# A change to a kernel

A Trainium2 kernel in raw Bass. Each change is traced through the code before it is run; then its result is given, and at the end why.

## The inputs

From the reference program:

~~~python
kernel_name = 'mk_adj_preln_d1_adj_r2_330335'
_drawn_inputs = setup_inputs
def setup_inputs(seed: int=0):
    np.random.seed(seed)
    _w = jnp.asarray
    def _rec_inputs():
        import jax
        import jax.numpy as jnp
        _gk = jax.random.key(seed)
        x = -0.003407 + 1.001 * jax.random.normal(jax.random.fold_in(_gk, 1), (64, 128, 128), jnp.float32)
        _a = jax.random.bernoulli(jax.random.fold_in(_gk, 2), 0.015625, (64, 128, 128))
        _a = jnp.logical_or(_a, jnp.swapaxes(_a, -1, -2))
        _a = jnp.logical_or(_a, jnp.eye(128, dtype=bool))
        _af = _a.astype(jnp.float32)
        _af = _af * jax.random.uniform(jax.random.fold_in(_gk, 3), (64, 128, 128), jnp.float32, 0.05, 1)
        adj = _af
        return (x, adj)
    x, adj = _rec_inputs()
    def _L0_gnn_setup():
        import jax, jax.numpy as jnp
        import numpy as np
        B, S, H, HID = (1, 512, 128, 128)
        LN_EPS = 1e-05
        def _layernorm(y, gamma, beta):
            mu = jnp.mean(y, axis=-1, keepdims=True)
            var = jnp.mean(jnp.square(y - mu), axis=-1, keepdims=True)
            return (y - mu) * jax.lax.rsqrt(var + LN_EPS) * gamma + beta
        key = jax.random.key(seed)
        ks = jax.random.split(key, 8)
        x = jax.random.normal(ks[0], (B, S, H), dtype=jnp.float32)
        adj = jax.random.uniform(ks[1], (B, S, S), dtype=jnp.float32)
        W1 = jax.random.normal(ks[2], (2 * H, HID), dtype=jnp.float32) / np.sqrt(2 * H)
        b1 = jnp.zeros((HID,), dtype=jnp.float32)
        W2 = jax.random.normal(ks[3], (HID, HID), dtype=jnp.float32) / np.sqrt(HID)
        b2 = jnp.zeros((HID,), dtype=jnp.float32)
        gamma = jnp.ones((HID,), dtype=jnp.float32)
        beta = jnp.zeros((HID,), dtype=jnp.float32)
        return {'x': x, 'adj': adj, 'W1': W1, 'b1': b1, 'W2': W2, 'b2': b2, 'gamma': gamma, 'beta': beta}
    _L0_gnn_all = _L0_gnn_setup()
    _L0_gnn_in = {k: v for k, v in _L0_gnn_all.items() if k in ('W1', 'b1', 'W2', 'b2', 'gamma', 'beta')}
    del _L0_gnn_all
    return {'x': x, 'adj': adj, 'L0_gnn_W1': _L0_gnn_in['W1'], 'L0_gnn_b1': _L0_gnn_in['b1'], 'L0_gnn_W2': _L0_gnn_in['W2'], 'L0_gnn_b2': _L0_gnn_in['b2'], 'L0_gnn_gamma': _L0_gnn_in['gamma'], 'L0_gnn_beta': _L0_gnn_in['beta']}
def setup_inputs(seed=0):
    import zlib
    import numpy as np
    out = dict(_drawn_inputs(seed))
    spreads = {'L0_gnn_b1': (0.0, 0.1),
     'L0_gnn_b2': (0.0, 0.1),
     'L0_gnn_gamma': (1.0, 0.2),
     'L0_gnn_beta': (0.0, 0.1)}
    factors = {}
    for name, (base, spread) in spreads.items():
        noise = np.random.default_rng([zlib.crc32(name.encode()), seed]).standard_normal(out[name].shape)
        drawn = base * np.exp(spread * noise) if base else spread * noise
        out[name] = jnp.asarray(drawn.astype(out[name].dtype))
    for name, factor in factors.items():
        out[name] = (out[name] * factor).astype(out[name].dtype)
    return out
~~~

## The kernel

This version passes the check below.

~~~python
import concourse.bass as bass
from concourse import mybir
from contextlib import ExitStack
def gnn_layer(nc, x, adj, w1, b1, w2, b2, gamma, beta, out):
    F32, F32R, F16, BF16, I32 = (mybir.dt.float32, mybir.dt.float32r, mybir.dt.float16,
                                 mybir.dt.bfloat16, mybir.dt.int32)
    ALU, ACT, AX = mybir.AluOpType, mybir.ActivationFunctionType, mybir.AxisListType
    BATCHES, NODES, FEAT = x.shape
    P = 128
    CHUNKS = 6
    EDGES = CHUNKS * P
    HALF = EDGES // 2
    WINDOWS = -(-NODES * NODES // EDGES)
    GB = 4
    GROUPS = BATCHES // GB
    BODY = 2 * GB
    HEAD = 2 * GB
    LOOPED = BATCHES - HEAD - BODY
    EPS = 1e-05
    assert NODES == P and FEAT == P and LOOPED % BODY == 0
    x_d = x.rearrange("b n f -> n b f")
    adj_d = adj.rearrange("b n m -> n b m")
    out_d = out.rearrange("b n f -> n b f")
    ctx = ExitStack()
    with ctx:
        def sb(name, shape, dt=F32):
            return ctx.enter_context(nc.sbuf_tensor(name, shape, dt))
        def pb(name, shape, dt=F32):
            return ctx.enter_context(nc.psum_tensor(name, shape, dt))
        def sem(name):
            return ctx.enter_context(nc.semaphore(name))
        ident = sb("ident", [P, P])
        before = sb("before", [P, P], BF16)
        upto = sb("upto", [P, P], BF16)
        minus_half = sb("minus_half", [P, CHUNKS])
        eps_x = sb("eps_x", [P, GB])
        eps_z = sb("eps_z", [P, CHUNKS])
        tri = sb("tri", [P, P])
        ones = sb("ones", [P, P], BF16)
        ones_f = sb("ones_f", [P, P])
        position_f = sb("position_f", [P, EDGES])
        position = sb("position", [P, EDGES], F16)
        number = sb("number", [P, EDGES], F16)
        number_col = sb("number_col", [P, CHUNKS])
        restart = sb("restart", [P, GB * P], BF16)
        w1_sb = sb("w1_sb", [P, 2 * P])
        b1_col = sb("b1_col", [P, 1])
        w2_in = sb("w2_in", [P, P])
        w2_c = sb("w2_c", [P, P])
        b2_all = sb("b2_all", [P, P])
        b2_c = sb("b2_c", [P, P])
        b2_part = sb("b2_part", [P, 3, P], BF16)
        b2_rest = sb("b2_rest", [P, 2, P])
        b2_rows = sb("b2_rows", [P, 3, P], BF16)
        b2_k = sb("b2_k", [P, P], BF16)
        mean_w = sb("mean_w", [P, 2])
        gamma_all = sb("gamma_all", [P, P])
        gamma_s = sb("gamma_s", [P, P])
        beta_all = sb("beta_all", [P, P])
        window = sb("window", [P, 1])
        most = sb("most", [P, GB])
        most_1 = sb("most_1", [P, 1])
        most_i = sb("most_i", [P, 1], I32)
        x_g = [sb(f"x_g{i}", [P, GB, P]) for i in range(2)]
        adj_g = [sb(f"adj_g{i}", [P, GB, P]) for i in range(2)]
        res_g = [sb(f"res_g{i}", [P, GB, P]) for i in range(2)]
        out_g = [sb(f"out_g{i}", [P, GB, P]) for i in range(2)]
        edge_g = [sb(f"edge_g{i}", [P, GB * P], BF16) for i in range(2)]
        rank_g = [sb(f"rank_g{i}", [P, GB * P]) for i in range(2)]
        count_g = sb("count_g", [P, GB], BF16)
        bound_g = [sb(f"bound_g{i}", [P, 2 * GB]) for i in range(2)]
        stats_g = sb("stats_g", [P, GB, 6])
        mv_g = [sb(f"mv_g{i}", [P, GB, 2]) for i in range(2)]
        rstd_g = [sb(f"rstd_g{i}", [P, GB]) for i in range(2)]
        degree_g = [sb(f"degree_g{i}", [P, GB]) for i in range(2)]
        r = sb("r", [P, P])
        rT = sb("rT", [P, P])
        numbers = [sb(f"numbers{i}", [P, P], F32R) for i in range(2)]
        past = sb("past", [P, EDGES], F16)
        src_hot = [sb(f"src_hot{i}", [P, EDGES], F32R) for i in range(2)]
        dst_hot = sb("dst_hot", [P, EDGES], F32R)
        proj_hi = [sb(f"proj_hi{i}", [P, 2 * P], F32R) for i in range(2)]
        proj_lo = [sb(f"proj_lo{i}", [P, 2 * P], F32R) for i in range(2)]
        table = [sb(f"table{i}", [P, 4 * P], F32R) for i in range(2)]
        hidden = sb("hidden", [P, EDGES])
        z_sb = [sb(f"z_sb{i}", [P, EDGES]) for i in range(2)]
        square = sb("square", [P, EDGES])
        sumsq = sb("sumsq", [P, CHUNKS])
        rstd = sb("rstd", [P, CHUNKS])
        own = sb("own", [P, EDGES], BF16)
        weight = [sb(f"weight{i}", [P, EDGES]) for i in range(4)]
        scaled = [sb(f"scaled{i}", [P, P]) for i in range(2)]
        xvar = sb("xvar", [P, GB])
        var = sb("var", [P, CHUNKS])
        beta_x = sb("beta_x", [P, P])
        bankA = pb("bankA", [P, 2, 512])
        bankZ = pb("bankZ", [P, 2, 512])
        bankW = pb("bankW", [P, CHUNKS, 2 * P])
        bankH = pb("bankH", [P, 512])
        edges_ps = bankA[:, :, 0:HALF]
        z_ps = bankZ[:, :, 0:HALF]
        out_ps = bankH[:, 0:P]
        bound_ps = bankH[:, 2 * P:2 * P + 2 * GB]
        xT_ps = bankH[:, 0:P]
        proj_ps = bankH[:, 0:2 * P]
        adjT_ps = bankH[:, 2 * P:3 * P]
        numT_ps = bankH[:, 3 * P:4 * P]
        def halves(t):
            return t.rearrange("p (a n) -> p a n", a=2)
        def chunk(t, k):
            return t[:, k * P:(k + 1) * P]
        def z_chunk(k):
            return bankZ[:, k // 3, (k % 3) * P:(k % 3 + 1) * P]
        r_done = sem("r_done")
        xT_done = sem("xT_done")
        rT_done = sem("rT_done")
        hi_done = sem("hi_done")
        lo_done = sem("lo_done")
        numbers_done = sem("numbers_done")
        past_done = sem("past_done")
        src_done = sem("src_done")
        tableT_done = sem("tableT_done")
        table_done = sem("table_done")
        adj_lo_done = sem("adj_lo_done")
        found_done = sem("found_done")
        dst_done = sem("dst_done")
        pre_done = sem("pre_done")
        hidden_done = sem("hidden_done")
        z_done = sem("z_done")
        sumsq_done = sem("sumsq_done")
        z_sb_done = sem("z_sb_done")
        var_done = sem("var_done")
        rstd_done = sem("rstd_done")
        rows_done = sem("rows_done")
        own_done = sem("own_done")
        weight_done = sem("weight_done")
        sum_done = sem("sum_done")
        scaled_done = sem("scaled_done")
        beta_done = sem("beta_done")
        base_done = sem("base_done")
        out_done = sem("out_done")
        edge_done = sem("edge_done")
        rank_done = sem("rank_done")
        count_done = sem("count_done")
        boundmm_done = sem("boundmm_done")
        bound_done = sem("bound_done")
        stats_done = sem("stats_done")
        mean_done = sem("mean_done")
        xvar_done = sem("xvar_done")
        xrstd_done = sem("xrstd_done")
        degree_done = sem("degree_done")
        x_in = [sem(f"x_in{i}") for i in range(2)]
        adj_in = [sem(f"adj_in{i}") for i in range(2)]
        res_in = [sem(f"res_in{i}") for i in range(2)]
        stored = [sem(f"stored{i}") for i in range(2)]
        params_in = sem("params_in")
        pool_set = sem("pool_set")
        const_set = sem("const_set")
        window_set = sem("window_set")
        flag_step = sem("flag_step")
        flag_set = sem("flag_set")
        block = ctx.enter_context(nc.Block())
        def reach(eng, s, value):
            if not isinstance(value, int) or value > 0:
                eng.wait_ge(s, value)
        def sweep(eng, step, done):
            for c in range(-3, HEAD):
                step(0, done, c, lambda b: 0 <= b < BATCHES)
            with eng.Fori(0, LOOPED - BODY + 1, BODY) as m:
                for c in range(HEAD, HEAD + BODY):
                    step(m, m + done, c, lambda b: True)
            for c in range(HEAD + LOOPED, BATCHES + GB):
                step(0, done, c, lambda b: 0 <= b < BATCHES)
        def sweeps(eng, make):
            sweep(eng, make(True), 0)
            if make.__name__ == "vector_steps":
                make.flag()
            eng.wait_ge(flag_set, 1)
            edges = eng.value_load(most_i[P - 1:P, 0:1], min_val=0, max_val=NODES * NODES)
            with eng.If(edges > EDGES):
                with eng.Fori(BATCHES, BATCHES * WINDOWS, BATCHES) as done:
                    if make.__name__ == "vector_steps":
                        make.advance(done)
                    sweep(eng, make(False), done)
        def groups_of(v, g):
            return (v // GB if isinstance(v, int) else v * 1 // GB) + g + 1
        def loads_of(v, g):
            return v * (16 // (2 * GB)) + 16 * (g // 2 + 1)
        @block.sync
        def _(sp):
            sp.dma_start(x_g[0][:, :, :], x_d[:, 0:GB, :]).then_inc(x_in[0], 16)
            sp.dma_start(adj_g[0][:, :, :], adj_d[:, 0:GB, :]).then_inc(adj_in[0], 16)
            for dst, src in ((w1_sb[:, 0:P], w1[0:P, :]), (w1_sb[:, P:2 * P], w1[P:2 * P, :]),
                             (b1_col[:, :], b1.rearrange("(k a) -> k a", a=1)), (w2_in[:, :], w2),
                             (b2_all[:, :], b2.partition_broadcast(P)),
                             (gamma_all[:, :], gamma.partition_broadcast(P)),
                             (beta_all[:, :], beta.partition_broadcast(P))):
                sp.dma_start(dst, src).then_inc(params_in, 16)
            def held(value):
                return value if isinstance(value, int) else sp.snap(value)
            def sync_steps(first):
                def step(m, v, c, live):
                    if c % GB == 3 and live(c - 4):
                        g = (c - 4) // GB
                        at = bass.ds(held(m + GB * g), GB)
                        sp.wait_ge(out_done, v + c - 4 + 1)
                        sp.dma_start(out_d[:, at, :], out_g[g % 2][:, :, :]).then_inc(stored[g % 2], 16)
                    g = c // GB + 1
                    if (c % GB == 0 or c == -3 and not first) and live(GB * g):
                        i = g % 2
                        at = bass.ds(held(m + GB * g), GB)
                        used = held(v + GB * (g - 1))
                        if not first:
                            used_out = held(v + GB * (g - 2) + GB)
                            last_store = held(loads_of(v, g) - 16 * GROUPS // 2)
                        if first:
                            reach(sp, base_done, used)
                        reach(sp, r_done, used)
                        reach(sp, tableT_done, used)
                        sp.dma_start(x_g[i][:, :, :], x_d[:, at, :]).then_inc(x_in[i], 16)
                        sp.dma_start(adj_g[i][:, :, :], adj_d[:, at, :]).then_inc(adj_in[i], 16)
                        if not first:
                            sp.wait_ge(stored[i], last_store)
                            sp.wait_ge(out_done, used_out)
                            sp.dma_start(res_g[i][:, :, :], out_d[:, at, :]).then_inc(res_in[i], 16)
                return step
            def all_stored(windows):
                for i in range(2):
                    sp.wait_ge(stored[i], 16 * (GROUPS // 2) * windows)
            sweep(sp, sync_steps(True), 0)
            all_stored(1)
            sp.wait_ge(flag_set, 1)
            edges = sp.value_load(most_i[P - 1:P, 0:1], min_val=0, max_val=NODES * NODES)
            with sp.If(edges > EDGES):
                with sp.Fori(BATCHES, BATCHES * WINDOWS, BATCHES) as done:
                    sweep(sp, sync_steps(False), done)
                all_stored(WINDOWS)
        @block.gpsimd
        def _(pool):
            pool.iota(position_f[:, :], [[1, EDGES]], base=0, channel_multiplier=0,
                      allow_small_or_imprecise_dtypes=True).then_inc(pool_set, 1)
            pool.iota(number_col[:, :], [[P, CHUNKS]], base=1, channel_multiplier=1,
                      allow_small_or_imprecise_dtypes=True).then_inc(pool_set, 1)
            pool.memset(ones_f[:, :], 1.0).then_inc(pool_set, 1)
            pool.memset(minus_half[:, :], -0.5).then_inc(pool_set, 1)
            pool.memset(eps_x[:, :], EPS).then_inc(pool_set, 1)
            pool.memset(eps_z[:, :], EPS * FEAT).then_inc(pool_set, 1)
            pool.wait_ge(pool_set, 6)
            for dst, op, base in ((ident, ALU.is_equal, 0), (tri, ALU.is_gt, 0)):
                pool.affine_select(out=dst[:, :], in_=ones_f[:, :], compare_op=op, fill=0.0, base=base,
                                   pattern=[[1, P]], channel_multiplier=-1).then_inc(pool_set, 1)
            def pool_steps(first):
                def step(m, v, c, live):
                    b = c
                    if live(b) and first:
                        g, k = b // GB, b % GB
                        pool.wait_ge(degree_done, (m // GB) + g + 1)
                        pool.wait_ge(x_in[g % 2], loads_of(v, g))
                        reach(pool, stored[g % 2], loads_of(v, g - 2))
                        reach(pool, base_done, v + b)
                        pool.tensor_tensor(beta_x[:, :], beta_all[:, :],
                                           degree_g[g % 2][:, k:k + 1].to_broadcast([P, P]),
                                           ALU.mult).then_inc(beta_done, 1)
                        pool.wait_ge(beta_done, v + b + 1)
                        pool.tensor_tensor(out_g[g % 2][:, k, :], x_g[g % 2][:, k, :], beta_x[:, :],
                                           ALU.add).then_inc(base_done, 1)
                    if live(c - 1):
                        b = c - 1
                        pool.wait_ge(sumsq_done, v + b + 1)
                        reach(pool, z_sb_done, v + b)
                        pool.tensor_tensor(var[:, :], sumsq[:, :], eps_z[:, :],
                                           ALU.add).then_inc(var_done, 1)
                        pool.wait_ge(var_done, v + b + 1)
                        pool.tensor_tensor(rstd[:, :], var[:, :], minus_half[:, :],
                                           ALU.pow).then_inc(rstd_done, 1)
                    b = c - 3
                    if live(b):
                        g, k = b // GB, b % GB
                        if first:
                            base = out_g[g % 2]
                            pool.wait_ge(base_done, v + b + 1)
                        else:
                            base = res_g[g % 2]
                            pool.wait_ge(res_in[g % 2], loads_of(v, g) - 16 * GROUPS // 2)
                            pool.wait_ge(stored[g % 2], loads_of(v, g - 2))
                        pool.wait_ge(scaled_done, v + b + 1)
                        pool.tensor_tensor(out_g[g % 2][:, k, :], base[:, k, :], scaled[b % 2][:, :],
                                           ALU.add).then_inc(out_done, 1)
                    if c % GB == 2 and live(c + 2):
                        g = (c + 2) // GB
                        pool.wait_ge(mean_done, groups_of(v, g))
                        reach(pool, xrstd_done, groups_of(v, g - 1))
                        pool.tensor_tensor(xvar[:, :], mv_g[g % 2][:, :, 1], eps_x[:, :],
                                           ALU.add).then_inc(xvar_done, 1)
                        pool.wait_ge(xvar_done, groups_of(v, g))
                        pool.tensor_tensor(rstd_g[g % 2][:, :], xvar[:, :], minus_half[:, 0:GB],
                                           ALU.pow).then_inc(xrstd_done, 1)
                return step
            sweeps(pool, pool_steps)
        @block.scalar
        def _(act):
            act.wait_ge(const_set, 1)
            def scalar_steps(first):
                def step(m, v, c, live):
                    if live(c + 1):
                        b = c + 1
                        act.wait_ge(xT_done, v + b + 1)
                        act.activation(rT[:, :], xT_ps, ACT.Copy).then_inc(rT_done, 1)
                    if live(c - 1):
                        b = c - 1
                        act.wait_ge(z_done, v + b + 1)
                        reach(act, rstd_done, v + b)
                        for k in range(CHUNKS):
                            last = act.activation(chunk(square, k), z_chunk(k), ACT.Square,
                                                  accum_out=sumsq[:, k:k + 1])
                        last.then_inc(sumsq_done, 1)
                    if live(c + 1):
                        b = c + 1
                        g, k = b // GB, b % GB
                        act.wait_ge(tableT_done, v + b + 1)
                        act.wait_ge(xrstd_done, groups_of(v, g))
                        act.activation(proj_hi[b % 2][:, :], proj_ps, ACT.Copy,
                                       scale=rstd_g[g % 2][:, k:k + 1]).then_inc(hi_done, 1)
                        act.activation(table[b % 2][:, 0:2 * P], bankH[:, 2 * P:4 * P], ACT.Copy)\
                           .then_inc(table_done, 1)
                    if live(c):
                        b = c
                        act.wait_ge(pre_done, v + b + 1)
                        act.activation(halves(hidden[:, :]), edges_ps, ACT.Relu, bias=b1_col[:, 0:1])\
                           .then_inc(hidden_done, 1)
                    if live(c - 1):
                        b = c - 1
                        act.wait_ge(rstd_done, v + b + 1)
                        reach(act, sum_done, v + b - 1)
                        for k in range(CHUNKS):
                            last = act.activation(chunk(z_sb[b % 2], k), z_chunk(k), ACT.Copy,
                                                  scale=rstd[:, k:k + 1])
                        last.then_inc(z_sb_done, 1)
                return step
            sweeps(act, scalar_steps)
        @block.vector
        def _(dve):
            made = [0]
            def then(ins):
                made[0] += 1
                ins.then_inc(window_set, 1)
                dve.wait_ge(window_set, made[0])
            then(dve.memset(restart[:, :], 1.0))
            dve.memset(ones[:, :], 1.0)
            dve.memset(window[:, :], 0.0)
            dve.memset(most[:, :], 0.0)
            for t in table:
                dve.memset(t[:, 3 * P:4 * P].bitcast(F32), 0.0)
            then(dve.memset(restart[:, :].rearrange("p (b n) -> p b n", b=GB)[:, :, 0:1], 0.0))
            dve.wait_ge(pool_set, 8)
            dve.tensor_copy(position[:, :], position_f[:, :])
            dve.tensor_scalar(number[:, :], position_f[:, :], 1.0, None, ALU.add)
            dve.tensor_copy(before[:, :], tri[:, :])
            then(dve.tensor_tensor(upto[:, :], tri[:, :], ident[:, :], ALU.add))
            dve.wait_ge(params_in, 16 * 7)
            dve.tensor_reduce(mean_w[:, 0:1], w2_in[:, :], AX.X, ALU.add)
            then(dve.tensor_reduce(mean_w[:, 1:2], b2_all[:, :], AX.X, ALU.add))
            then(dve.tensor_scalar(mean_w[:, :], mean_w[:, :], 1.0 / FEAT, None, ALU.mult))
            dve.tensor_scalar(w2_c[:, :], w2_in[:, :], mean_w[:, 0:1], None, ALU.subtract)
            then(dve.tensor_scalar(b2_c[:, :], b2_all[:, :], mean_w[:, 1:2], None, ALU.subtract))
            then(dve.tensor_copy(b2_part[:, 0, :], b2_c[:, :]))
            then(dve.tensor_tensor(b2_rest[:, 0, :], b2_c[:, :], b2_part[:, 0, :], ALU.subtract))
            then(dve.tensor_copy(b2_part[:, 1, :], b2_rest[:, 0, :]))
            then(dve.tensor_tensor(b2_rest[:, 1, :], b2_rest[:, 0, :], b2_part[:, 1, :], ALU.subtract))
            then(dve.tensor_copy(b2_part[:, 2, :], b2_rest[:, 1, :]))
            for n in range(3):
                last = dve.tensor_scalar(b2_rows[:, n, :], b2_part[:, n, :], ident[:, n:n + 1], None, ALU.mult)
            then(last)
            then(dve.tensor_tensor(b2_rows[:, 0, :], b2_rows[:, 0, :], b2_rows[:, 1, :], ALU.add))
            dve.tensor_tensor(b2_k[:, :], b2_rows[:, 0, :], b2_rows[:, 2, :], ALU.add)
            dve.tensor_scalar(gamma_s[:, :], gamma_all[:, :], float(FEAT) ** 0.5, None, ALU.mult)\
               .then_inc(const_set, 1)
            def vector_steps(first):
                def step(m, v, c, live):
                    if live(c - 3):
                        b = c - 3
                        dve.wait_ge(sum_done, v + b + 1)
                        reach(dve, out_done, v + b - 1)
                        dve.tensor_tensor(scaled[b % 2][:, :], out_ps, gamma_s[:, :],
                                          ALU.mult).then_inc(scaled_done, 1)
                    if c % GB == 3 and live(c + 1):
                        g = (c + 1) // GB
                        i = g % 2
                        dve.wait_ge(boundmm_done, groups_of(v, g))
                        if first:
                            dve.tensor_tensor(most[:, :], bound_ps[:, GB:2 * GB], most[:, :], ALU.max)\
                               .then_inc(flag_step, 1)
                        dve.tensor_scalar(bound_g[i][:, :], bound_ps, window[:, 0:1], None, ALU.subtract)\
                           .then_inc(bound_done, 1)
                    if live(c):
                        b = c
                        dve.wait_ge(found_done, v + b + 1)
                        dve.tensor_tensor(halves(dst_hot[:, :]), edges_ps, halves(number[:, :]),
                                          ALU.is_equal).then_inc(dst_done, 1)
                    if live(c - 1):
                        b = c - 1
                        dve.wait_ge(own_done, v + b + 1)
                        reach(dve, sum_done, v + b - 3)
                        dve.tensor_tensor(weight[b % 4][:, :].rearrange("p (k n) -> p k n", k=CHUNKS),
                                          bankW[:, :, 0:P],
                                          own[:, :].rearrange("p (k n) -> p k n", k=CHUNKS),
                                          ALU.mult).then_inc(weight_done, 1)
                    if c % GB == 2 and live(c + 2):
                        g = (c + 2) // GB
                        i = g % 2
                        dve.wait_ge(x_in[i], loads_of(v, g))
                        for k in range(GB):
                            last = dve.bn_stats(stats_g[:, k, :], x_g[i][:, k, :])
                        last.then_inc(stats_done, 1)
                    if live(c + 1):
                        b = c + 1
                        g, k = b // GB, b % GB
                        at = slice(k * P, (k + 1) * P)
                        first_edge = bound_g[g % 2][:, k:k + 1]
                        end_edge = bound_g[g % 2][:, GB + k:GB + k + 1]
                        dve.wait_ge(bound_done, groups_of(v, g))
                        dve.scalar_tensor_tensor(numbers[b % 2][:, :], rank_g[g % 2][:, at], first_edge,
                                                 edge_g[g % 2][:, at], ALU.add, ALU.mult)\
                           .then_inc(numbers_done, 1)
                        dve.tensor_scalar(past[:, :], position[:, :], end_edge, None, ALU.is_ge)\
                           .then_inc(past_done, 1)
                        dve.wait_ge(past_done, v + b + 1)
                        dve.scalar_tensor_tensor(src_hot[b % 2][:, :], position[:, :], first_edge,
                                                 past[:, :], ALU.is_ge, ALU.subtract)\
                           .then_inc(src_done, 1)
                    if c % GB == 1 and live(c + 3):
                        g = (c + 3) // GB
                        i = g % 2
                        dve.wait_ge(adj_in[i], loads_of(v, g))
                        dve.tensor_scalar(edge_g[i][:, :], adj_g[i][:, :, :].rearrange("p b n -> p (b n)"),
                                          0.0, None, ALU.not_equal).then_inc(edge_done, 1)
                        dve.wait_ge(edge_done, groups_of(v, g))
                        dve.tensor_tensor_scan(rank_g[i][:, :], restart[:, :], edge_g[i][:, :], 0.0,
                                               ALU.mult, ALU.add).then_inc(rank_done, 1)
                    if c % GB == 2 and live(c + 2):
                        g = (c + 2) // GB
                        i = g % 2
                        dve.wait_ge(stats_done, groups_of(v, g))
                        dve.wait_ge(rank_done, groups_of(v, g))
                        dve.tensor_copy(count_g[:, :], rank_g[i][:, P - 1:GB * P:P]).then_inc(count_done, 1)
                        for k in range(GB):
                            last = dve.bn_aggr(mv_g[i][:, k, :], stats_g[:, k, :])
                        last.then_inc(mean_done, 1)
                    if c % GB == 3 and live(c + 1) and first:
                        g = (c + 1) // GB
                        dve.tensor_reduce(degree_g[g % 2][:, :], adj_g[g % 2][:, :, :], AX.X, ALU.add)\
                           .then_inc(degree_done, 1)
                    if live(c + 1):
                        b = c + 1
                        g, k = b // GB, b % GB
                        dve.wait_ge(table_done, v + b + 1)
                        dve.scalar_tensor_tensor(proj_lo[b % 2][:, :], proj_ps, rstd_g[g % 2][:, k:k + 1],
                                                 proj_hi[b % 2][:, :].bitcast(F32), ALU.mult, ALU.subtract)\
                           .then_inc(lo_done, 1)
                        dve.tensor_tensor(table[b % 2][:, 2 * P:3 * P], adjT_ps,
                                          table[b % 2][:, 0:P].bitcast(F32), ALU.subtract)\
                           .then_inc(adj_lo_done, 1)
                    if live(c + 2):
                        b = c + 2
                        g, k = b // GB, b % GB
                        dve.wait_ge(mean_done, groups_of(v, g))
                        reach(dve, xT_done, v + b)
                        dve.tensor_scalar(r[:, :], x_g[g % 2][:, k, :], mv_g[g % 2][:, k, 0:1], 0.0,
                                          ALU.subtract, ALU.max).then_inc(r_done, 1)
                    if live(c):
                        b = c
                        dve.wait_ge(rows_done, v + b + 1)
                        dve.tensor_tensor(own[:, :].rearrange("p (k n) -> p k n", k=CHUNKS),
                                          bankW[:, :, P:2 * P],
                                          number_col[:, :].unsqueeze(2).to_broadcast([P, CHUNKS, P]),
                                          ALU.is_equal).then_inc(own_done, 1)
                return step
            def flag():
                dve.wait_ge(flag_step, GROUPS)
                dve.tensor_reduce(most_1[:, :], most[:, :], AX.X, ALU.max).then_inc(flag_step, 1)
                dve.wait_ge(flag_step, GROUPS + 1)
                dve.tensor_copy(most_i[:, :], most_1[:, :]).then_inc(flag_set, 1)
            sweep(dve, vector_steps(True), 0)
            flag()
            dve.wait_ge(flag_set, 1)
            edges = dve.value_load(most_i[P - 1:P, 0:1], min_val=0, max_val=NODES * NODES)
            with dve.If(edges > EDGES):
                with dve.Fori(BATCHES, BATCHES * WINDOWS, BATCHES) as done:
                    dve.wait_ge(bound_done, groups_of(done, -1))
                    dve.tensor_scalar(window[:, :], window[:, :], float(EDGES), None, ALU.add)
                    sweep(dve, vector_steps(False), done)
        @block.tensor
        def _(pe):
            pe.wait_ge(const_set, 1)
            def tensor_steps(first):
                def step(m, v, c, live):
                    if live(c):
                        b = c
                        pe.wait_ge(src_done, v + b + 1)
                        pe.wait_ge(numbers_done, v + b + 1)
                        reach(pe, hidden_done, v + b)
                        for a in range(2):
                            last = pe.matmul(bankA[:, a, 0:HALF], numbers[b % 2][:, :],
                                             src_hot[b % 2][:, a * HALF:(a + 1) * HALF], start=True, stop=True)
                        last.then_inc(found_done, 1)
                    if live(c + 1):
                        b = c + 1
                        pe.wait_ge(r_done, v + b + 1)
                        reach(pe, lo_done, v + b)
                        reach(pe, adj_lo_done, v + b)
                        reach(pe, scaled_done, v + b - 3)
                        if b % GB == 0:
                            pe.wait_ge(bound_done, groups_of(v, b // GB))
                        pe.transpose(xT_ps, r[:, :], ident[:, :]).then_inc(xT_done, 1)
                    if live(c - 1):
                        b = c - 1
                        pe.wait_ge(hidden_done, v + b + 1)
                        reach(pe, z_sb_done, v + b)
                        for a in range(2):
                            pe.matmul(bankZ[:, a, 0:HALF].rearrange("p (k n) -> p k n", n=P), ones[:, :],
                                      b2_k[:, :].unsqueeze(1).to_broadcast([P, HALF // P, P]),
                                      start=True, stop=False, skip_group_check=True)
                            for k in range(3 * a, 3 * a + 3):
                                last = pe.matmul(z_chunk(k), chunk(hidden, k), w2_c[:, :],
                                                 start=False, stop=True, skip_group_check=True)
                        last.then_inc(z_done, 1)
                    if live(c + 1):
                        b = c + 1
                        g, k = b // GB, b % GB
                        pe.wait_ge(rT_done, v + b + 1)
                        pe.matmul(proj_ps, rT[:, :], w1_sb[:, :], start=True, stop=True)
                        pe.wait_ge(numbers_done, v + b + 1)
                        pe.wait_ge(adj_in[g % 2], loads_of(v, g))
                        pe.transpose(adjT_ps, adj_g[g % 2][:, k, :], ident[:, :])
                        pe.transpose(numT_ps, numbers[b % 2][:, :].bitcast(F32), ident[:, :])\
                          .then_inc(tableT_done, 1)
                    if live(c):
                        b = c
                        pe.wait_ge(dst_done, v + b + 1)
                        pe.wait_ge(lo_done, v + b + 1)
                        for n, (t, at, hot) in enumerate(
                                ((proj_hi, 0, src_hot[b % 2]), (proj_lo, 0, src_hot[b % 2]),
                                 (proj_hi, P, dst_hot), (proj_lo, P, dst_hot))):
                            for a in range(2):
                                last = pe.matmul(bankA[:, a, 0:HALF], t[b % 2][:, at:at + P],
                                                 hot[:, a * HALF:(a + 1) * HALF], start=(n == 0), stop=(n == 3))
                        last.then_inc(pre_done, 1)
                    if live(c):
                        b = c
                        pe.wait_ge(adj_lo_done, v + b + 1)
                        reach(pe, weight_done, v + b)
                        for k in range(CHUNKS):
                            for n in range(2):
                                last = pe.matmul(bankW[:, k, :], chunk(dst_hot, k),
                                                 table[b % 2][:, 2 * n * P:2 * (n + 1) * P],
                                                 start=(n == 0), stop=(n == 1))
                        last.then_inc(rows_done, 1)
                    if c % GB == 2 and live(c + 2):
                        g = (c + 2) // GB
                        pe.wait_ge(count_done, groups_of(v, g))
                        reach(pe, adj_lo_done, v + max(c + 2, 0))
                        reach(pe, scaled_done, v + max(c - 2, 0))
                        pe.matmul(bound_ps[:, 0:GB], before[:, :], count_g[:, :], start=True, stop=True)
                        pe.matmul(bound_ps[:, GB:2 * GB], upto[:, :], count_g[:, :], start=True, stop=True)\
                          .then_inc(boundmm_done, 1)
                    if live(c - 2):
                        b = c - 2
                        reach(pe, adj_lo_done, v + min(b + 4, BATCHES))
                        reach(pe, scaled_done, v + b)
                        pe.wait_ge(weight_done, v + b + 1)
                        pe.wait_ge(z_sb_done, v + b + 1)
                        for k in range(CHUNKS):
                            last = pe.matmul(out_ps, chunk(weight[b % 4], k), chunk(z_sb[b % 2], k),
                                             start=(k == 0), stop=(k == CHUNKS - 1))
                        last.then_inc(sum_done, 1)
                return step
            sweeps(pe, tensor_steps)
_INS = ['x', 'adj', 'L0_gnn_W1', 'L0_gnn_b1', 'L0_gnn_W2', 'L0_gnn_b2', 'L0_gnn_gamma', 'L0_gnn_beta']
def kernel(**inputs):
    import numpy as _np
    import concourse.bacc as _bacc
    from concourse import mybir as _mybir
    from concourse.bass_utils import run_bass_kernel_spmd as _run
    nc = _bacc.Bacc("TRN2", target_bir_lowering=False, num_devices=1)
    arrays, args = {}, []
    for name in _INS:
        a = _np.ascontiguousarray(inputs[name])
        arrays[f"in_{name}"] = a
        args.append(nc.dram_tensor(f"in_{name}", a.shape, _mybir.dt.from_np(a.dtype), kind="ExternalInput").ap())
    out = nc.dram_tensor("out", inputs["x"].shape, _mybir.dt.float32, kind="ExternalOutput").ap()
    gnn_layer(nc, *args, out)
    r = _run(nc, [arrays], core_ids=[0])
    return r.results[0]["out"]
~~~

## The check

Each version is built for the chip and then run in the instruction-level simulator with its race detector on. The run must end, and the outputs must be finite and agree with the reference within bounds. A version can fail by a data race, a semaphore race, a deadlock, NaN or inf, wrong values, a read of memory that it has not written, or a refusal by the build. The simulator fills memory that was never written with NaN and refuses most reads of bytes that still belong to an earlier tile.

## Change 1, to the kernel above

~~~diff
--- before.py
+++ after.py
@@ -38,7 +38,6 @@
         tri = sb("tri", [P, P])
         ones = sb("ones", [P, P], BF16)
         ones_f = sb("ones_f", [P, P])
-        position_f = sb("position_f", [P, EDGES])
         position = sb("position", [P, EDGES], F16)
         number = sb("number", [P, EDGES], F16)
         number_col = sb("number_col", [P, CHUNKS])
@@ -92,6 +91,7 @@
         scaled = [sb(f"scaled{i}", [P, P]) for i in range(2)]
         xvar = sb("xvar", [P, GB])
         var = sb("var", [P, CHUNKS])
+        scratch = sb("scratch", [P, GB])
         beta_x = sb("beta_x", [P, P])
         bankA = pb("bankA", [P, 2, 512])
         bankZ = pb("bankZ", [P, 2, 512])
@@ -126,9 +126,9 @@
         dst_done = sem("dst_done")
         pre_done = sem("pre_done")
         hidden_done = sem("hidden_done")
-        z_done = sem("z_done")
+        z_done = [sem(f"z_done{a}") for a in range(2)]
         sumsq_done = sem("sumsq_done")
-        z_sb_done = sem("z_sb_done")
+        z_sb_done = [sem(f"z_sb_done{a}") for a in range(2)]
         var_done = sem("var_done")
         rstd_done = sem("rstd_done")
         rows_done = sem("rows_done")
@@ -237,7 +237,7 @@
                 all_stored(WINDOWS)
         @block.gpsimd
         def _(pool):
-            pool.iota(position_f[:, :], [[1, EDGES]], base=0, channel_multiplier=0,
+            pool.iota(position[:, :], [[1, EDGES]], base=0, channel_multiplier=0,
                       allow_small_or_imprecise_dtypes=True).then_inc(pool_set, 1)
             pool.iota(number_col[:, :], [[P, CHUNKS]], base=1, channel_multiplier=1,
                       allow_small_or_imprecise_dtypes=True).then_inc(pool_set, 1)
@@ -267,7 +267,7 @@
                     if live(c - 1):
                         b = c - 1
                         pool.wait_ge(sumsq_done, v + b + 1)
-                        reach(pool, z_sb_done, v + b)
+                        reach(pool, z_sb_done[1], v + b)
                         pool.tensor_tensor(var[:, :], sumsq[:, :], eps_z[:, :],
                                            ALU.add).then_inc(var_done, 1)
                         pool.wait_ge(var_done, v + b + 1)
@@ -299,7 +299,8 @@
             sweeps(pool, pool_steps)
         @block.scalar
         def _(act):
-            act.wait_ge(const_set, 1)
+            act.wait_ge(pool_set, 6)
+            act.activation(scratch[:, :], eps_x[:, :], ACT.Copy)
             def scalar_steps(first):
                 def step(m, v, c, live):
                     if live(c + 1):
@@ -308,11 +309,12 @@
                         act.activation(rT[:, :], xT_ps, ACT.Copy).then_inc(rT_done, 1)
                     if live(c - 1):
                         b = c - 1
-                        act.wait_ge(z_done, v + b + 1)
                         reach(act, rstd_done, v + b)
-                        for k in range(CHUNKS):
-                            last = act.activation(chunk(square, k), z_chunk(k), ACT.Square,
-                                                  accum_out=sumsq[:, k:k + 1])
+                        for a in range(2):
+                            act.wait_ge(z_done[a], v + b + 1)
+                            for k in range(3 * a, 3 * a + 3):
+                                last = act.activation(chunk(square, k), z_chunk(k), ACT.Square,
+                                                      accum_out=sumsq[:, k:k + 1])
                         last.then_inc(sumsq_done, 1)
                     if live(c + 1):
                         b = c + 1
@@ -325,6 +327,8 @@
                            .then_inc(table_done, 1)
                     if live(c):
                         b = c
+                        if first and c == 0:
+                            act.wait_ge(params_in, 16 * 7)
                         act.wait_ge(pre_done, v + b + 1)
                         act.activation(halves(hidden[:, :]), edges_ps, ACT.Relu, bias=b1_col[:, 0:1])\
                            .then_inc(hidden_done, 1)
@@ -332,10 +336,11 @@
                         b = c - 1
                         act.wait_ge(rstd_done, v + b + 1)
                         reach(act, sum_done, v + b - 1)
-                        for k in range(CHUNKS):
-                            last = act.activation(chunk(z_sb[b % 2], k), z_chunk(k), ACT.Copy,
-                                                  scale=rstd[:, k:k + 1])
-                        last.then_inc(z_sb_done, 1)
+                        for a in range(2):
+                            for k in range(3 * a, 3 * a + 3):
+                                last = act.activation(chunk(z_sb[b % 2], k), z_chunk(k), ACT.Copy,
+                                                      scale=rstd[:, k:k + 1])
+                            last.then_inc(z_sb_done[a], 1)
                 return step
             sweeps(act, scalar_steps)
         @block.vector
@@ -353,30 +358,32 @@
                 dve.memset(t[:, 3 * P:4 * P].bitcast(F32), 0.0)
             then(dve.memset(restart[:, :].rearrange("p (b n) -> p b n", b=GB)[:, :, 0:1], 0.0))
             dve.wait_ge(pool_set, 8)
-            dve.tensor_copy(position[:, :], position_f[:, :])
-            dve.tensor_scalar(number[:, :], position_f[:, :], 1.0, None, ALU.add)
+            dve.tensor_scalar(number[:, :], position[:, :], 1.0, None, ALU.add)
             dve.tensor_copy(before[:, :], tri[:, :])
-            then(dve.tensor_tensor(upto[:, :], tri[:, :], ident[:, :], ALU.add))
-            dve.wait_ge(params_in, 16 * 7)
-            dve.tensor_reduce(mean_w[:, 0:1], w2_in[:, :], AX.X, ALU.add)
-            then(dve.tensor_reduce(mean_w[:, 1:2], b2_all[:, :], AX.X, ALU.add))
-            then(dve.tensor_scalar(mean_w[:, :], mean_w[:, :], 1.0 / FEAT, None, ALU.mult))
-            dve.tensor_scalar(w2_c[:, :], w2_in[:, :], mean_w[:, 0:1], None, ALU.subtract)
-            then(dve.tensor_scalar(b2_c[:, :], b2_all[:, :], mean_w[:, 1:2], None, ALU.subtract))
-            then(dve.tensor_copy(b2_part[:, 0, :], b2_c[:, :]))
-            then(dve.tensor_tensor(b2_rest[:, 0, :], b2_c[:, :], b2_part[:, 0, :], ALU.subtract))
-            then(dve.tensor_copy(b2_part[:, 1, :], b2_rest[:, 0, :]))
-            then(dve.tensor_tensor(b2_rest[:, 1, :], b2_rest[:, 0, :], b2_part[:, 1, :], ALU.subtract))
-            then(dve.tensor_copy(b2_part[:, 2, :], b2_rest[:, 1, :]))
-            for n in range(3):
-                last = dve.tensor_scalar(b2_rows[:, n, :], b2_part[:, n, :], ident[:, n:n + 1], None, ALU.mult)
-            then(last)
-            then(dve.tensor_tensor(b2_rows[:, 0, :], b2_rows[:, 0, :], b2_rows[:, 1, :], ALU.add))
-            dve.tensor_tensor(b2_k[:, :], b2_rows[:, 0, :], b2_rows[:, 2, :], ALU.add)
-            dve.tensor_scalar(gamma_s[:, :], gamma_all[:, :], float(FEAT) ** 0.5, None, ALU.mult)\
-               .then_inc(const_set, 1)
+            dve.tensor_tensor(upto[:, :], tri[:, :], ident[:, :], ALU.add).then_inc(const_set, 1)
+            def parameters():
+                dve.wait_ge(params_in, 16 * 7)
+                dve.tensor_reduce(mean_w[:, 0:1], w2_in[:, :], AX.X, ALU.add)
+                then(dve.tensor_reduce(mean_w[:, 1:2], b2_all[:, :], AX.X, ALU.add))
+                then(dve.tensor_scalar(mean_w[:, :], mean_w[:, :], 1.0 / FEAT, None, ALU.mult))
+                dve.tensor_scalar(w2_c[:, :], w2_in[:, :], mean_w[:, 0:1], None, ALU.subtract)
+                then(dve.tensor_scalar(b2_c[:, :], b2_all[:, :], mean_w[:, 1:2], None, ALU.subtract))
+                then(dve.tensor_copy(b2_part[:, 0, :], b2_c[:, :]))
+                then(dve.tensor_tensor(b2_rest[:, 0, :], b2_c[:, :], b2_part[:, 0, :], ALU.subtract))
+                then(dve.tensor_copy(b2_part[:, 1, :], b2_rest[:, 0, :]))
+                then(dve.tensor_tensor(b2_rest[:, 1, :], b2_rest[:, 0, :], b2_part[:, 1, :], ALU.subtract))
+                then(dve.tensor_copy(b2_part[:, 2, :], b2_rest[:, 1, :]))
+                for n in range(3):
+                    last = dve.tensor_scalar(b2_rows[:, n, :], b2_part[:, n, :], ident[:, n:n + 1], None, ALU.mult)
+                then(last)
+                then(dve.tensor_tensor(b2_rows[:, 0, :], b2_rows[:, 0, :], b2_rows[:, 1, :], ALU.add))
+                dve.tensor_tensor(b2_k[:, :], b2_rows[:, 0, :], b2_rows[:, 2, :], ALU.add)
+                dve.tensor_scalar(gamma_s[:, :], gamma_all[:, :], float(FEAT) ** 0.5, None, ALU.mult)\
+                   .then_inc(const_set, 1)
             def vector_steps(first):
                 def step(m, v, c, live):
+                    if first and c == 0:
+                        parameters()
                     if live(c - 3):
                         b = c - 3
                         dve.wait_ge(sum_done, v + b + 1)
@@ -503,30 +510,33 @@
                             last = pe.matmul(bankA[:, a, 0:HALF], numbers[b % 2][:, :],
                                              src_hot[b % 2][:, a * HALF:(a + 1) * HALF], start=True, stop=True)
                         last.then_inc(found_done, 1)
-                    if live(c + 1):
-                        b = c + 1
-                        pe.wait_ge(r_done, v + b + 1)
-                        reach(pe, lo_done, v + b)
-                        reach(pe, adj_lo_done, v + b)
-                        reach(pe, scaled_done, v + b - 3)
-                        if b % GB == 0:
-                            pe.wait_ge(bound_done, groups_of(v, b // GB))
-                        pe.transpose(xT_ps, r[:, :], ident[:, :]).then_inc(xT_done, 1)
-                    if live(c - 1):
-                        b = c - 1
-                        pe.wait_ge(hidden_done, v + b + 1)
-                        reach(pe, z_sb_done, v + b)
-                        for a in range(2):
+                    for a in range(2):
+                        if live(c - 1):
+                            b = c - 1
+                            if first and b == 0:
+                                pe.wait_ge(const_set, 2)
+                            pe.wait_ge(hidden_done, v + b + 1)
+                            reach(pe, z_sb_done[a], v + b)
                             pe.matmul(bankZ[:, a, 0:HALF].rearrange("p (k n) -> p k n", n=P), ones[:, :],
                                       b2_k[:, :].unsqueeze(1).to_broadcast([P, HALF // P, P]),
                                       start=True, stop=False, skip_group_check=True)
                             for k in range(3 * a, 3 * a + 3):
                                 last = pe.matmul(z_chunk(k), chunk(hidden, k), w2_c[:, :],
                                                  start=False, stop=True, skip_group_check=True)
-                        last.then_inc(z_done, 1)
+                            last.then_inc(z_done[a], 1)
+                        if live(c + 1) and a == 0:
+                            b = c + 1
+                            pe.wait_ge(r_done, v + b + 1)
+                            reach(pe, adj_lo_done, v + b)
+                            reach(pe, scaled_done, v + b - 3)
+                            if b % GB == 0:
+                                pe.wait_ge(bound_done, groups_of(v, b // GB))
+                            pe.transpose(xT_ps, r[:, :], ident[:, :]).then_inc(xT_done, 1)
                     if live(c + 1):
                         b = c + 1
                         g, k = b // GB, b % GB
+                        if first and b == 0:
+                            pe.wait_ge(params_in, 16 * 7)
                         pe.wait_ge(rT_done, v + b + 1)
                         pe.matmul(proj_ps, rT[:, :], w1_sb[:, :], start=True, stop=True)
                         pe.wait_ge(numbers_done, v + b + 1)
@@ -568,7 +578,7 @@
                         reach(pe, adj_lo_done, v + min(b + 4, BATCHES))
                         reach(pe, scaled_done, v + b)
                         pe.wait_ge(weight_done, v + b + 1)
-                        pe.wait_ge(z_sb_done, v + b + 1)
+                        pe.wait_ge(z_sb_done[1], v + b + 1)
                         for k in range(CHUNKS):
                             last = pe.matmul(out_ps, chunk(weight[b % 4], k), chunk(z_sb[b % 2], k),
                                              start=(k == 0), stop=(k == CHUNKS - 1))
~~~

### Trace

1. Hunks in order.
 - `position_f` is dropped, `scratch` [P, GB] is added, and the iota now writes F16 `position`.
 - `z_done` and `z_sb_done` become pairs, one per bank of `bankZ`.
 - Pool's `var` wait uses `z_sb_done[1]`.
 - ACT's opening wait becomes `pool_set` 6, followed by a Copy into `scratch`.
 - ACT's squares and z copies are split by half.
 - ACT gains a `params_in` wait at c = 0.
 - On DVE, `upto` now carries the first `const_set` increment. Parameter work moves into `parameters()`, called at c == 0 of the first sweep, and raises `const_set` to 2.
 - PE issues z half 0, then xT, then z half 1. It loses `reach(pe, lo_done, v + b)` and gains waits on `const_set` 2 and `params_in`.
 - The sum waits on `z_sb_done[1]`.

2. Are the iota and `number` sound? `position` holds 0..767, exact in fp16 (integers to 2048), and the iota carries `allow_small_or_imprecise_dtypes=True`. DVE reads it after `dve.wait_ge(pool_set, 8)`. Pool itself waits for 6 before the two affine selects, so 8 implies that the iota finished. `number` reaches 768, also exact. Its first reader is `dst_hot` at c = 0, behind the waits of `parameters()`. No stale name remains, since every use of `position_f` is gone.

3. Is the `scratch` Copy legal and ordered? It reads `eps_x`, the fifth of the six increments. Counts 7 and 8 can only follow Pool's own wait for 6, so the wait means what it says. Nothing reads `scratch`.

4. Half semaphores, traced at c = 1 (b = 0). PE waits `const_set` 2 and `hidden_done` 1, writes bank 0 of `bankZ` and raises `z_done[0]`. It then issues xT for b = 2, writes bank 1 and raises `z_done[1]`. ACT first copies rT for b = 2, then squares half 0 and half 1, each behind its own wait. At c = 2, PE's half 0 waits `z_sb_done[0]` ≥ 1, raised after ACT's three scaled copies of that half, with the squares earlier in the same FIFO. Half 1 waits `z_sb_done[1]` ≥ 1. At a middle body trip with v = 16 and c = 8, half a waits `z_sb_done[a]` ≥ 23, one per earlier batch. The last batch, 63, appears as b = c - 1 at c = 64, when live(c + 1) is false, so only z is issued. Counts agree.

5. Can the new PE order cycle? At c, z half 0 needs `hidden_done` for c - 1, which ACT gives in step c - 1 from PE's pre matmuls of step c - 1. xT needs `r_done` of c + 1, from DVE's step c - 1. ACT's step c takes rT before the squares, and PE gives xT before z half 1, so ACT's wait on `z_done[1]` follows something PE reaches without ACT's rT. The proj matmul waits rT after both halves. No loop here.

6. Dropped `lo_done` wait before xT. `xT_ps` covers columns 0:128 of `bankH`, inside `proj_ps`, which DVE reads for `proj_lo`. PE still waits `reach(pe, adj_lo_done, v + b)`. DVE issues `proj_lo` directly before the `adjT_ps` subtraction that carries `adj_lo_done`. The Trainium skill's PSUM page calls the VectorE queue strict FIFO, and an engine-attached increment fires on completion, so the later one implies that the earlier read is over. ACT's read for `proj_hi` precedes `table_done`, which DVE awaits before both. Closed.

7. Who now guarantees the parameters? The old code had DVE wait `params_in` 112 before any step, so any DVE increment later implied that all seven loads had landed. Readers:
 - `w1_sb`: PE at c = -1, b = 0, behind the new `pe.wait_ge(params_in, 16 * 7)`.
 - `b1_col`: ACT at c = 0, behind its new wait.
 - `w2_in`, `b2_all`, `gamma_all`: DVE inside `parameters()`, behind its wait.
 - `w2_c`, `b2_k`: PE at c = 1, behind `const_set` 2.
 - `beta_all`: Pool, `pool.tensor_tensor(beta_x[:, :], beta_all[:, :], ...)`. No hunk adds a wait there.

8. Is `beta_all` covered transitively? Pool's first such instruction is at c = 0, b = 0. Its waits are `degree_done` ≥ 1 and `x_in[0]` ≥ 16. `stored` with g - 2 = -2 gives 0, so `reach` skips it, and `base_done` 0 is skipped too. Pool's earlier waits are `pool_set` 6, then at c = -2 `mean_done` 1 and `xvar_done` 1. So the question is whether `degree_done` 1 implies `params_in` 112.

9. DVE raises `degree_done` for g = 0 under `c % GB == 3 and live(c + 1) and first`, at c = -1 (-1 % 4 is 3). `parameters()` comes at c = 0, after it. DVE waits before that point:
 - c = -3 (-3 % 4 is 1): `adj_in[0]`, `edge_done`.
 - c = -2: `x_in[0]`, `stats_done`, `rank_done`, `mean_done`.
 - c = -1: `boundmm_done` 1, `bound_done`, `past_done`.
 `boundmm_done` 1 comes from PE at c = -2, behind `count_done`, while PE's `params_in` wait is at c = -1. Within DVE's c = -1 step, the `table_done` wait, which would carry PE's parameter wait, stands after the degree reduce. Hence no chain reaches `params_in`.

10. Could DMA order help? `beta_all` is the seventh parameter load on SP, issued after `x_g[0]` and `adj_g[0]`. The Trainium skill's DMA page says that DMAs through one issuing engine are not completed in order, and only the full completion count shows that data landed. `x_in[0]` and `adj_in[0]` concern earlier transfers and say nothing of the ninth. So the write of `beta_all` and Pool's read at c = 0 are unordered. Later Pool iterations do not mend the first.

11. What would be seen? DVE's edge compare, the scan, bn_stats and the reduce take time after the adj load, so the small parameter load may well have landed, and the values may be right. If it has not, Pool reads unwritten bytes. In either timing the pair of accesses is unordered, which a race detector reports independent of the values.

12. Remaining places. `gamma_s` is written in `parameters()` and first read by DVE at c = 3, after many waits. `before`, `ones`, `ident` and `upto` reach PE through `const_set` 1: `upto` completes after the earlier DVE work, and Pool's `ident` is behind `pool_set` 8. `parameters()` runs once, since c == 0 occurs only in the prologue, and the loop begins at 8. The sum's `z_sb_done[1]` covers half 0 by ACT's FIFO.

13. Weighing: one fault stands, on every schedule: the `beta_all` load against Pool's first `beta_x` multiply, since the wait that once covered it moved behind the degree reduce. A read of unwritten memory is possible only with a late load, so it ranks below. The forecast is a data race.

Verdict before the run: it fails with a data race (chance of passing: 6 in 100).

### Result

The version failed with a data race.

~~~text
RaceCondition: Single-core race (core 0)
READ(beta_all) without proper synchronization with prior op WRITE(beta_all) that updates params_in to 112, but this READ only waited on params_in >= 0. The prior op is SDMA packets on HWDGE queue of SP (qSPDynamicHW) engines 0,1,2,3,4,5,6,7,8,9,10,11,12,13,14,15 (#8 on engine 0).
Prior Instruction I-60 :  SP DMACopy out=[dt.float32@beta_all_set:[[128, 128], [1, 128]]] in=[dt.float32@in_L0_gnn_beta_set:[[0, 128], [1, 128]]] queue=qSPDynamicHW mode=Copy oob_is_err=True cce_op=AluOpType.bypass single_packet=False ant_dge_precooked=True  update:S[params_in]+=16
Current Instruction I-280 :  PL TensorTensor wait:S[x_in0]>=16 out=[dt.float32@beta_x_set:[[128, 128], [1, 128]]] in=[dt.float32@beta_all_set:[[128, 128], [1, 128]], dt.float32@degree_g0_set:[[4, 128], [0, 128]]] op=AluOpType.mult  update:S[beta_done]++1
~~~

## Trying a fix

Steps 7 to 10 found this fault. The message pairs I-60, the SP load of `beta_all` that brings `params_in` to 112, with I-280, Pool's first `beta_x` multiply, whose printed wait is only `x_in0` >= 16. Pool needs its own wait for all seven loads there.

~~~diff
--- before.py
+++ after.py
@@ -259,4 +259,6 @@
                         reach(pool, stored[g % 2], loads_of(v, g - 2))
                         reach(pool, base_done, v + b)
+                        if c == 0:
+                            pool.wait_ge(params_in, 16 * 7)
                         pool.tensor_tensor(beta_x[:, :], beta_all[:, :],
                                            degree_g[g % 2][:, k:k + 1].to_broadcast([P, P]),
~~~

The count 112 needs every parameter load complete, so the first multiply follows the write of `beta_all`, and later multiplies follow in Pool's program. SP issues all seven loads before its first step wait, so no new cycle forms, and c == 0 occurs once, in the prologue. The other parameter readers have waits in step 7. The remaining risk is a fault hidden behind this one, perhaps in the split `bankZ` order or the dropped `lo_done` wait; both appear ordered. Chance of passing: 90 in 100.

The patched version passed the check.

The pass confirms that Pool's own full-count wait closes the `beta_all` pair and that no further fault stops the check; the patched version was not run on a chip. The wait cures the fault. It holds Pool's first base multiply, and the Pool work after it, until all seven parameter loads have landed, though the multiply itself needs only `beta_all`. A DVE wait on `params_in` before the first `degree_done` reduce is another place, but would hold DVE's later work too.

## Why change 1 failed

The deciding rule, from the Trainium skill's DMA page, is that completion is not FIFO per issuing engine and only the full increment shows landed data. Before the change, DVE's parameter wait stood ahead of its first step, so every `degree_done` that Pool awaited carried it. A chip could read stale `beta_all` if the load is late; how often was not run.

The trace in hindsight. The forecast was right. Step 9 decided it: `degree_done` for group 0 is raised at c = -1, ahead of `parameters()` at c == 0, and PE's `params_in` wait at c = -1 comes after the c = -2 matmuls behind `boundmm_done` 1. Step 10 correctly refused DMA issue order as cover. The failing run stopped early and left the split z semaphores and the dropped `lo_done` wait open; the patched version passed with both in place, in line with steps 4 to 6, though neither was tested alone. Whether the load can be late enough to give wrong values, step 11's doubt, was not run.

To carry over. When a start-up DMA wait on one engine is moved later, list every engine that reads the loaded buffers. For each one without its own full-count wait before its first read, check that an increment it does await is still ordered after the moved wait or after another full-count wait, directly or through other engines' waits.
